# A change to a kernel

A Trainium2 kernel in raw Bass. Each change is traced through the code before it is run; then its result is given, and at the end why.

## The inputs

From the reference program:

~~~python
kernel_name = 'mk_xattn_ffn_d4_seqx_r8_503d05'
~~~

The reference program's inputs, by name, type and shape:

~~~text
x: float32 [8, 128, 128]
ctx_1024: float32 [8, 128, 128]
mask_Bx1x1xS2_if1: int32 [8, 1, 1, 128]
mask_1x1xSxS2_if1: int32 [1, 1, 128, 128]
mask_1x1xSxS2_fk0: float32 [1, 1, 128, 128]
L0_xattn_Wv: float32 [8, 8]
L0_xattn_Wk: float32 [8, 8]
L0_xattn_Wq: float32 [8, 8]
L0_xattn_Wo: float32 [128, 128]
L0_xattn_bo: float32 [128]
L0_ffn_wqkv: float32 [2, 128, 1536]
L0_ffn_q_scale: float32 [2, 64]
L0_ffn_k_scale: float32 [2, 64]
L0_ffn_wo: float32 [2, 512, 128]
L0_ffn_ln_g: float32 [2, 128]
L0_ffn_ln_b: float32 [2, 128]
L0_ffn_w1: float32 [2, 128, 682]
L0_ffn_b1: float32 [2, 682]
L0_ffn_w2: float32 [2, 341, 128]
L0_ffn_b2: float32 [2, 128]
L1_xattn_Wq: float32 [128, 128]
L1_xattn_bq: float32 [128]
L1_xattn_Wk: float32 [128, 128]
L1_xattn_bk: float32 [128]
L1_xattn_Wv: float32 [128, 128]
L1_xattn_bv: float32 [128]
L1_xattn_Wo: float32 [128, 128]
L1_xattn_bo: float32 [128]
L1_ffn_centroids: float32 [8, 128]
L1_ffn_gamma: float32 [8, 128]
L1_ffn_beta: float32 [8, 128]
L1_ffn_W1: float32 [8, 512, 128]
L1_ffn_b1: float32 [8, 512]
L1_ffn_W2: float32 [8, 128, 512]
L1_ffn_b2: float32 [8, 128]
L2_xattn_Wq: float32 [128, 128]
L2_xattn_bq: float32 [128]
L2_xattn_Wk: float32 [128, 128]
L2_xattn_bk: float32 [128]
L2_xattn_Wv: float32 [128, 128]
L2_xattn_bv: float32 [128]
L2_xattn_Wo: float32 [128, 128]
L2_xattn_bo: float32 [128]
L2_ffn_w_router: float32 [128, 32]
L2_ffn_w_gate: float32 [32, 128, 128]
L2_ffn_w_up: float32 [32, 128, 128]
L2_ffn_w_down: float32 [32, 128, 128]
L3_xattn_Wq: float32 [8, 8]
L3_xattn_Wk: float32 [8, 8]
L3_xattn_Wv: float32 [8, 8]
L3_ffn_gate_weight: float32 [8, 128]
L3_ffn_w_gate: float32 [8, 64, 128]
L3_ffn_w_up: float32 [8, 64, 128]
L3_ffn_w_down: float32 [8, 128, 64]
L3_ffn_ws_gate: float32 [128, 128]
L3_ffn_ws_up: float32 [128, 128]
L3_ffn_ws_down: float32 [128, 128]
~~~

## The kernel

This version passes the check below. Parts that the changes do not touch are left out, as marked.

~~~python
from contextlib import ExitStack
import concourse.bass as bass
from concourse import mybir
ALU = mybir.AluOpType
ACT = mybir.ActivationFunctionType
AX = mybir.AxisListType
F32 = mybir.dt.float32
I32 = mybir.dt.int32
B = 8
P = 128
T = B * P
HB = B // 2
HALF = T // 2
NX = 4
XH, XD = 16, 8
LH, LD = 8, 64
LAYERS = 2
WINDOW = 64
HID = 341
HCH = [(0, 128), (128, 128), (256, HID - 256)]
E1, F1 = 8, 512
FC1 = F1 // P
E2, C2 = 32, 40
# ... lines 24 to 29 stand in the diff
EPS = 1e-5
NEG = -float(2 ** 100)
# ... lines 32 to 34 left out
        self.sem = sem
        self.base = 0
class Core:
    def __init__(self, nc, ctx):
        self.nc = nc
        self.ctx = ctx
        self.counts = {}
        self.made = {}
    def sb(self, name, shape, dt=F32):
        return self.ctx.enter_context(self.nc.sbuf_tensor(name, shape, dt))
    def fresh(self, ctx, name, shape, dt=F32):
        self.made[name] = self.made.get(name, 0) + 1
        return ctx.enter_context(self.nc.sbuf_tensor(f"{name}_{self.made[name]}", shape, dt))
    def count(self, name):
        if name not in self.counts:
            self.counts[name] = Count(self.ctx.enter_context(self.nc.semaphore(name)))
# ... lines 51 to 59 stand in the diff
    k.std, k.rs = k.sb("std", [P, B]), k.sb("rs", [P, B])
    k.ident, k.ones, k.zeros = k.sb("ident", [P, P]), k.sb("ones", [P, HALF]), k.sb("zeros", [P, P])
    k.band, k.mask1, k.mask3 = k.sb("band", [P, P]), k.sb("mask1", [P, P]), k.sb("mask3", [P, P])
    k.negkeys = k.sb("negkeys", [P, B, P])
# ... lines 64 to 79 stand in the diff
                sp.dma_start(k.ctxT[:, 0:HALF], d["ctxT"][:, 0:HALF]).then_inc(load_v.sem, 16)
                sp.dma_start(bv[:, :], d["bv"].to_broadcast([P, NX * P])).then_inc(load_v.sem, 16)
                sp.dma_start(k.x[:, :, :], d["x"]).then_inc(load.sem, 16)
                sp.dma_start(keys_i[:, :, :], d["keys"].to_broadcast([P, B, P])).then_inc(load.sem, 16)
                sp.dma_start(mask1_i[:, :], d["mask1"]).then_inc(load.sem, 16)
# ... lines 85 to 91 stand in the diff
                a.dma_start(k.ctxT[:, HALF:T], d["ctxT"][:, HALF:T]).then_inc(load_v.sem, 16)
                a.dma_start(k.wk[:, :, :], d["wk"]).then_inc(load.sem, 16)
                a.dma_start(k.wq[:, :, :], d["wq"]).then_inc(load.sem, 16)
                a.dma_start(k.wo[:, :, :], d["wo"]).then_inc(load.sem, 16)
            @block.gpsimd
            def _(g):
# ... lines 98 to 107 left out
                g.wait_ge(made.sem, 7)
                g.affine_select(out=k.band[:, :], in_=k.band[:, :], compare_op=ALU.is_ge, fill=NEG,
                                base=WINDOW, pattern=[[1, P]], channel_multiplier=-1).then_inc(made.sem, 1)
# ... lines 111 to 124 stand in the diff
            def _(t):
                t.wait_ge(load_v.sem, 64)
# ... lines 127 to 138 stand in the diff
                v.bn_stats(k.st[:, b, :], src(b)).then_inc(stats.sem, 1)
            for b in range(B):
# ... lines 141 to 185 left out
def query_projections(k, a):
    nc, ps = k.nc, k.ps
    qready, qout = k.count("pj_qready"), k.count("pj_qout")
    units = [(g, h) for g in range(4) for h in range(2)]
    with nc.Block() as block:
        @block.tensor
        def _(t):
            for n, (g, h) in enumerate(units):
                t.matmul(ps[:, n, :], k.wq[:, a, g * P:(g + 1) * P], k.xnT[:, h * HALF:(h + 1) * HALF],
                         start=True, stop=True).then_inc(qready.sem, 1)
# ... lines 196 to 200 left out
        def _(s):
            for n in range(0, len(units), 2):
                dst, src, bias = take(n)
                s.wait_ge(qready.sem, qready.base + n + 1)
                s.activation(dst, src, ACT.Identity, bias=bias).then_inc(qout.sem, 1)
        @block.vector
        def _(v):
            for n in range(1, len(units), 2):
                dst, src, bias = take(n)
                v.wait_ge(qready.sem, qready.base + n + 1)
                v.tensor_scalar(dst, src, bias, None, ALU.add).then_inc(qout.sem, 1)
        if a < 3:
            @block.gpsimd
            def _(g):
                g.tensor_tensor(k.x[:, :, :], k.x[:, :, :],
                                k.bo[:, a, :].unsqueeze(1).to_broadcast([P, B, P]), ALU.add)
    for s in (qready, qout):
        s.base += len(units)
def over_batches(eng, step):
    step(0, 0, 0)
    step(1, 1, 1)
    with eng.Fori(0, (B - 4) // 2) as i:
        step(2 * i + 2, 0, 2)
# ... lines 224 to 230 stand in the diff
    G = 2 if local else 4
    W = LD if local else XD
    NH = 4 * G
    R = 2 if local else 4
# ... lines 235 to 240 left out
     oturned, oT_out, projected, res) = (k.count("at_" + n) for n in (
        "scored", "times", "zeroed", "top", "minus", "expd", "turned", "evac_even",
        "evac_odd", "pv", "recip", "normed", "oturned", "oT_out", "projected", "res"))
    with ExitStack() as own:
        def sb(name, shape):
            return k.fresh(own, name, shape)
# ... lines 247 to 249 left out
        ro, on, oT = sb("ro", [P, NH]), sb("on", [P, NH, W]), sb("oT", [P, CH * P])
# ... lines 251 to 267 left out
        with nc.Block() as block:
            @block.sync
            def _(sp):
                def copy(b, p):
# ... lines 272 to 274 left out
                    for r in range(R):
                        rows = slice(r * P // R, (r + 1) * P // R)
# ... lines 277 to 279 left out
                with sp.Fori(0, (B - 2) // 2) as i:
                    for p in range(2):
                        if kind == 0:
                            sp.wait_ge(top.sem, top.base + NH * (2 * i + p + 1))
# ... lines 284 to 289 stand in the diff
                    t.wait_ge(slot_in[p].sem, slot_in[p].base + copies * (8 * (b - p) + 16))
                    if not first and select:
# ... lines 292 to 294 left out
                    for c in range(g * 4 // R, (g + 1) * 4 // R):
                        at = c * R * P - g * 4 * P
# ... lines 297 to 452 left out
                def step(b, p, place):
                    if place < B - 1:
                        shift(b + 1, 1 - p)
# ... lines 456 to 504 left out
        times.base += G * B
        zeroed.base += G * B
# ... lines 507 to 520 stand in the diff
                t.transpose(ps[:, b // HB, P * (b % HB):P * (b % HB) + P], y[:, b, :],
                            k.ident[:, :]).then_inc(turned.sem, 1)
        @block.scalar
        def _(a):
            for h in range(2):
                a.wait_ge(turned.sem, turned.base + HB * (h + 1))
                dst = hT[:, h * HALF:(h + 1) * HALF].rearrange("p (b t) -> p b t", b=HB)
                src = ps[:, h, :].rearrange("p (b t) -> p b t", b=HB)
                a.activation(dst[0:P // 2], src[0:P // 2], ACT.Copy).then_inc(out.sem, 1)
                a.activation(dst[P // 2:P, :, 1:P], src[P // 2:P, :, 0:P - 1], ACT.Copy).then_inc(out.sem, 1)
    turned.base += B
    out.base += 4
def local_qkv(k, hT, wqkv, v2, tab_a, tab_b):
    nc, ps = k.nc, k.ps
    slot_in = [k.count("lq_slot0_in"), k.count("lq_slot1_in")]
    made, raw_out, v_out, squared, rotated, swapped, summed, norms, rstd, added, scaled, turned, out = (
        k.count("lq_" + n) for n in ("made", "raw_out", "v_out", "squared", "rotated", "swapped", "summed",
                                     "norms", "rstd", "added", "scaled", "turned", "out"))
    with ExitStack() as own:
        def sb(name, shape):
            return k.fresh(own, name, shape)
# ... lines 542 to 544 left out
        half = LD // 2
        with nc.Block() as block:
# ... lines 547 to 573 left out
                def step(b, p, place):
                    if place < B - 1:
                        qkv(b + 1, 1 - p, place == 0)
                    turn(b, p, place == 0)
# ... lines 578 to 604 left out
                def step(b, p, place):
                    if place < B - 1:
                        take(b + 1, 1 - p, place == 0)
                    give(b)
                    if place < B - 1:
                        norm(b + 1, 1 - p)
# ... lines 611 to 615 left out
            def _(v):
# ... lines 617 to 637 left out
                def step(b, p, place):
                    if place < B - 1:
                        rotate(b + 1, 1 - p, place == 0)
                        scale(b + 1, 1 - p)
# ... lines 642 to 645 left out
            def _(g):
# ... lines 647 to 655 left out
                def step(b, p, place):
                    if place < B - 1:
                        swap(b + 1, 1 - p, place == 0)
# ... lines 659 to 662 left out
    for s, n in ((made, 3), (raw_out, 2), (v_out, 1), (squared, 1), (rotated, 1), (swapped, 2),
                 (summed, 2), (norms, 1), (rstd, 1), (added, 1), (scaled, 1), (turned, 2), (out, 2)):
# ... lines 665 to 671 stand in the diff
        gl = k.fresh(own, "gl", [P, 2, HALF])
        uT = k.fresh(own, "uT", [P, 2, NC, HALF])
        with nc.Block() as block:
            @block.tensor
            def _(t):
                def up(n):
# ... lines 678 to 681 left out
                    for w in range(2):
                        t.matmul(ps[0:m, 2 * (n % 2) + w, :], w1[:, w * HID + o:w * HID + o + m],
                                 hT[:, h * HALF:(h + 1) * HALF], start=True, stop=True)\
                         .then_inc(made.sem, 1)
                def down(h):
                    t.wait_ge(gated.sem, gated.base + NC * (h + 1))
# ... lines 688 to 696 stand in the diff
                down(0)
                for n in range(NC + 1, 2 * NC):
                    up(n)
                down(1)
            @block.scalar
            def _(a):
                for n, (h, c) in enumerate(units):
                    m = HCH[c][1]
                    a.wait_ge(made.sem, made.base + 2 * n + 2)
                    if n >= 2:
                        a.wait_ge(gated.sem, gated.base + n - 1)
                    a.activation(gl[0:m, n % 2, :], ps[0:m, 2 * (n % 2) + 1, :], ACT.Gelu,
                                 bias=b1[0:m, 1, c:c + 1]).then_inc(gelud.sem, 1)
# ... lines 710 to 715 stand in the diff
                     .then_inc(res.sem, 1)
                for n, (h, c) in enumerate(units):
                    m = HCH[c][1]
                    v.wait_ge(gelud.sem, gelud.base + n + 1)
                    v.scalar_tensor_tensor(out=uT[0:m, h, c, :], in0=ps[0:m, 2 * (n % 2), :],
                                           scalar=b1[0:m, 0, c:c + 1], in1=gl[0:m, n % 2, :],
# ... lines 722 to 778 stand in the diff
        @block.tensor
        def _(t):
            for b in range(B):
                t.transpose(k.ps[:, 2 + b // HB, P * (b % HB):P * (b % HB) + P], hT[:, b * P:(b + 1) * P],
                            k.ident[:, :])
# ... lines 784 to 786 left out
        def _(v):
            v.tensor_tensor(k.x[:, :, :], k.x[:, :, :], y[:, :, :], ALU.add)
def route(v, done, vals, iota, top, at, first, hot):
# ... lines 790 to 796 left out
    then(v.tensor_tensor(at, vals, spread(top, e), ALU.is_equal))
    then(v.scalar_tensor_tensor(out=at, in0=at, scalar=-64.0, in1=places, op0=ALU.mult, op1=ALU.add))
    then(v.tensor_reduce(first, at, AX.X, ALU.min))
# ... lines 800 to 807 stand in the diff
    layer_norm(k, lambda b: k.x[:, b, :], k.xn, k.xnT)
    with ExitStack() as own:
# ... lines 810 to 816 stand in the diff
        w1, w2, eb = sb("w1s", [P, 2, F1]), sb("w2s", [P, 2, FC1, P]), sb("ebs", [P, 2, 2 + FC1])
        hT, r1 = sb("h1T", [P, 2, T]), sb("r1", [P, 2, FC1, HALF])
        layer_norm(k, lambda b: k.xn[:, b, :], zn, zT)
# ... lines 820 to 831 stand in the diff
                m.then_inc(scored.sem, 1)
                t.wait_ge(routed.sem, 1)
# ... lines 834 to 841 left out
            def _(v):
                v.wait_ge(scored.sem, 1)
                v.tensor_copy(sc[:, :, :], ps[:, 0, 0:B * E1].rearrange("p (b e) -> p b e", b=B))\
# ... lines 845 to 852 stand in the diff
                    v.tensor_copy(acc[:, HB * h:HB * h + HB, :],
                                  ps[:, 4 + h, :].rearrange("p (b c) -> p b c", b=HB))
            @block.scalar
            def _(a):
                a.wait_ge(routed.sem, 1)
                a.activation(alpha[:, :], top[:, :], ACT.Sigmoid).then_inc(alpha_out.sem, 1)
                for h in range(2):
                    a.wait_ge(turned.sem, HB * (h + 1))
                    a.activation(hotT[:, h * HALF:(h + 1) * HALF], ps[0:E1, 1 + h, :], ACT.Copy)\
                     .then_inc(hot_out.sem, 1)
# ... lines 863 to 879 stand in the diff
                    t.wait_ge(w_in[p].sem, 24 * (e - p) + 48)
# ... lines 881 to 902 left out
            def _(a):
                def step(e, p, place):
# ... lines 905 to 943 left out
def finish_gated(k, acc, gate):
    nc = k.nc
    gated = k.count("fg_gated")
    with nc.Block() as block:
        @block.vector
        def _(v):
            for b in range(B):
                v.scalar_tensor_tensor(out=k.xn[:, b, :], in0=acc[:, b, :], scalar=gate[:, b:b + 1],
                                       in1=k.xn[:, b, :], op0=ALU.mult, op1=ALU.add).then_inc(gated.sem, 1)
            v.wait_ge(gated.sem, gated.base + B)
            v.tensor_tensor(k.x[:, :, :], k.x[:, :, :], k.xn[:, :, :], ALU.add)
# ... lines 955 to 968 stand in the diff
        gate, slot, slot_row = sb("gate", [P, B]), sb("slot_of", [P, B]), sb("slot_row", [P, T])
# ... lines 970 to 988 stand in the diff
                    g.iota(slots_i[:, :], pattern=[[1, SLOTS]], base=0, channel_multiplier=0)\
# ... lines 990 to 994 left out
                    g.affine_select(out=tri[:, :], in_=tri[:, :], compare_op=ALU.is_gt, fill=0.0, base=0,
# ... lines 996 to 1002 stand in the diff
                    m.then_inc(scored.sem, 1)
                    t.wait_ge(iota_made.sem, 5)
                    t.wait_ge(routed.sem, 1)
                    flat = hot[:, :, :].rearrange("p b e -> p (b e)")
# ... lines 1007 to 1031 left out
                def _(v):
# ... lines 1033 to 1042 left out
                    v.tensor_tensor(pr[:, :, :], ps[:, 0, 0:B * E2].rearrange("p (b e) -> p b e", b=B),
                                    spread(top[:, :], E2), ALU.subtract).then_inc(lessed.sem, 1)
                    v.wait_ge(expd.sem, 1)
# ... lines 1046 to 1052 stand in the diff
                    v.wait_ge(counted.sem, 2)
                    for b in range(1, B):
# ... lines 1055 to 1064 left out
                    for b in range(B):
                        v.tensor_scalar(dg[:, b, :], k.ident[:, :], slot[:, b:b + 1], None, ALU.mult)\
                         .then_inc(diag.sem, 1)
# ... lines 1068 to 1118 stand in the diff
                        silu(s + 1, 1 - p)
                    a.wait_ge(down.sem, s + 1)
                    a.activation(yT[:, bass.ds(s * GB, GB)], ps[:, 4 + p, 0:GB], ACT.Copy).then_inc(y_out.sem, 1)
# ... lines 1122 to 1125 left out
            def _(v):
                def step(s, p, place):
                    v.wait_ge(silud.sem, s + 1)
                    if place > 1:
                        v.wait_ge(down.sem, s - 1)
                    v.tensor_tensor(hid[:, p, :], sg[:, p, :], ps[:, 2 * p + 1, 0:GB], ALU.mult)\
                     .then_inc(hid_made.sem, 1)
# ... lines 1133 to 1135 left out
        with nc.Block() as block:
# ... lines 1137 to 1149 left out
            def _(a):
                for n, (lo, hi) in enumerate(((0, 4), (4, 8), (8, SCH))):
                    a.wait_ge(yturned.sem, hi)
                    a.activation(ysl[:, lo:hi, :], ps[:, n, 0:(hi - lo) * P].rearrange("p (c h) -> p c h", h=P),
                                 ACT.Copy).then_inc(y_sb_out.sem, 1)
            @block.vector
            def _(v):
                for b in range(B):
                    v.wait_ge(back_made.sem, 2 * (b // 2) + 2)
                    v.scalar_tensor_tensor(out=k.xn[:, b, :], in0=ps[:, 4 + b // 2, P * (b % 2):P * (b % 2) + P],
                                           scalar=gate[:, b:b + 1], in1=k.xn[:, b, :], op0=ALU.mult,
# ... lines 1161 to 1191 stand in the diff
                m.then_inc(scored.sem, 1)
                t.wait_ge(routed.sem, 1)
# ... lines 1194 to 1206 left out
            def _(v):
                def then(m):
# ... lines 1209 to 1220 stand in the diff
                then(v.tensor_tensor(hot1[:, :, :], hot1[:, :, :], spread(top1[:, :], E3), ALU.mult))
                then(v.tensor_tensor(hot2[:, :, :], hot2[:, :, :], spread(top2[:, :], E3), ALU.mult))
                then(v.tensor_tensor(mix[:, :, :], hot1[:, :, :], hot2[:, :, :], ALU.add))
                then(v.tensor_scalar(tot[:, :], tot[:, :], ROUTED_SCALE, None, ALU.mult))
                v.tensor_tensor(mix[:, :, :], mix[:, :, :], spread(tot[:, :], E3), ALU.mult)\
                 .then_inc(routed.sem, 1)
# ... lines 1227 to 1232 stand in the diff
                        t.wait_ge(hid_made.sem, n - 1)
                    cols = slice(h * HALF, (h + 1) * HALF)
# ... lines 1235 to 1241 left out
                def downs(h):
# ... lines 1243 to 1255 left out
            def _(a):
                for n in range(2 * CH3):
                    a.wait_ge(up.sem, 2 * n + 1)
                    if n >= 2:
                        a.wait_ge(mixed.sem, n - 1)
                    a.activation(sg[:, n % 2, :], ps[:, 3 * (n % 2), :], ACT.Silu).then_inc(silud.sem, 1)
# ... lines 1262 to 1281 left out
def store(k, out):
    done = k.count("stored")
    with k.nc.Block() as block:
        @block.sync
# ... lines 1286 to 1311 stand in the diff
    out[..., 0:XD] = m.reshape(m.shape[:-1] + (4, 4, XD))
    return out.reshape(m.shape[:-1] + (4 * P,))
# ... lines 1314 to 1318 left out
def layouts(np, i):
# ... lines 1320 to 1344 left out
    w2 = np.zeros((LAYERS, nch * P, P), f)
    w2[:, 0:HID] = i["L0_ffn_w2"]
    d["w2"] = c(w2.reshape(LAYERS, nch, P, P).transpose(2, 0, 1, 3))
    b1 = np.zeros((LAYERS, 2, nch * P), f)
# ... lines 1349 to 1353 left out
    half = np.arange(0, LD, 2, dtype=f)
# ... lines 1355 to 1357 left out
    base = (half + f(0.4 * LD)) / f(1.4 * LD)
    sc = base[None] ** ((t - P // 2) / f(WINDOW // 2))[:, None]
    sc = np.concatenate([sc, sc], 1)
# ... lines 1361 to 1378 left out
    d["wu3"] = chunks(i["L3_ffn_w_up"], i["L3_ffn_ws_up"])
    down = np.concatenate([i["L3_ffn_w_down"].transpose(0, 2, 1).reshape(E3 * I3, P), i["L3_ffn_ws_down"].T])
# ... lines 1381 to 1387 stand in the diff
    from concourse.bass_utils import run_bass_kernel_spmd as _run
    nc = _bacc.Bacc("TRN2", target_bir_lowering=False, num_devices=1)
    arrays = {"in_" + n: np.ascontiguousarray(a) for n, a in
              layouts(np, {n: np.asarray(a) for n, a in inputs.items()}).items()}
# ... lines 1392 to 1396 stand in the diff
~~~

## The check

Each version is built for the chip and then run in the instruction-level simulator with its race detector on. The run must end, and the outputs must be finite and agree with the reference within bounds. A version can fail by a data race, a semaphore race, a deadlock, NaN or inf, wrong values, a read of memory that it has not written, or a refusal by the build. The simulator fills memory that was never written with NaN and refuses most reads of bytes that still belong to an earlier tile.

## Change 1, to the kernel above

~~~diff
--- before.py
+++ after.py
@@ -24,6 +24,9 @@
 SLOTS = E2 * C2
 SCH = SLOTS // P
 SPAN2 = 4
+SPANS = E2 // SPAN2
+SPANS_FIRST = 2
+SPANS_AHEAD = SPANS_FIRST + (B - 2) // 2
 E3, I3 = 8, 64
 CH3 = E3 * I3 // P + 1
 ROUTED_SCALE = 2.5
@@ -51,9 +54,7 @@
         return self.counts[name]
 def spread(ap, n):
     return ap.unsqueeze(len(ap.shape)).to_broadcast(list(ap.shape) + [n])
-def setup(k, d):
-    nc = k.nc
-    load_v, load, made = (k.count(n) for n in ("su_load_v", "su_load", "su_made"))
+def shared_memory(k):
     k.x, k.xn = k.sb("x", [P, B, P]), k.sb("xn", [P, B, P])
     k.xnT, k.ctxT = k.sb("xnT", [P, T]), k.sb("ctxT", [P, T])
     k.st, k.mv = k.sb("st", [P, B, 6]), k.sb("mv", [P, B, 2])
@@ -64,16 +65,25 @@
     k.wq, k.wk = k.sb("wq", [P, NX, 4 * P]), k.sb("wk", [P, NX, 4 * P])
     k.bqk, k.wo, k.bo = k.sb("bqk", [P, NX, 2, 4]), k.sb("wo", [P, 3, P]), k.sb("bo", [P, 3, P])
     k.v1 = k.sb("v1", [P, B, NX, XH, XD + 1])
-    k.qkT = k.sb("qkT", [P, B, 2, 4, P])
-    k.kslot = k.sb("kslot", [P, 2, 4, 4, P])
+    k.work = k.sb("work", [P, 12 * T])
+    k.qkT = k.work[:, 0:8 * T].rearrange("p (b w c t) -> p b w c t", b=B, w=2, c=4)
+    k.kslot_flat = k.work[:, 8 * T:12 * T]
+    k.kslot = k.kslot_flat.rearrange("p (s c r t) -> p s c r t", s=2, c=4, r=4)
+    k.cent, k.t1b2 = k.sb("cent", [P, E1]), k.sb("t1b2s", [E1, P])
+    k.rw, k.gw, k.sel = k.sb("rw", [P, E2]), k.sb("gw", [P, E3]), k.sb("sel", [E3, CH3 - 1, P])
+    k.iota = k.sb("iota", [P, E2])
     k.eps = k.sb("eps", [P, 1])
     k.prime, k.prime2 = k.sb("prime", [P, 1]), k.sb("prime2", [P, 1])
+def setup(k, d):
+    nc = k.nc
+    load_v, load, made = (k.count(n) for n in ("su_load_v", "su_load", "su_made"))
     with ExitStack() as own:
         def sb(name, shape, dt=F32):
             return k.fresh(own, name, shape, dt)
         wv, bv = sb("wv", [P, NX * P]), sb("bv", [P, NX * P])
         keys_i, mask1_i = sb("keys_i", [P, B, P], I32), sb("mask1_i", [P, P], I32)
         vready = k.count("su_v")
+        LOADS = 15
         with nc.Block() as block:
             @block.sync
             def _(sp):
@@ -85,7 +95,19 @@
                 sp.dma_start(k.mask3[:, :], d["mask3"]).then_inc(load.sem, 16)
                 sp.dma_start(k.bqk[:, :, :, :], d["bqk"]).then_inc(load.sem, 16)
                 sp.dma_start(k.bo[:, :, :], d["bo"].to_broadcast([P, 3, P])).then_inc(load.sem, 16)
-                sp.wait_ge(load.sem, 16 * 9)
+                sp.dma_start(k.cent[:, :], d["cent"]).then_inc(load.sem, 16)
+                sp.dma_start(k.t1b2[:, :], d["t1b2"]).then_inc(load.sem, 16)
+                sp.dma_start(k.rw[:, :], d["rw"]).then_inc(load.sem, 16)
+                sp.dma_start(k.gw[:, :], d["gw"]).then_inc(load.sem, 16)
+                sp.dma_start(k.sel[:, :, :], d["sel"]).then_inc(load.sem, 16)
+                sp.dma_start(k.iota[:, :], d["iota"].to_broadcast([P, E2])).then_inc(load.sem, 16)
+                sp.wait_ge(load.sem, 16 * LOADS)
+                for name in ("rotc", "rots", "b1", "gb"):
+                    sp.dma_start(k.lt[name][:], d[name]).then_inc(k.lt_load.sem, 16)
+                sp.dma_start(k.lt["b2"][:, :, :], d["b2"].to_broadcast([P, LAYERS, P])).then_inc(k.lt_load.sem, 16)
+                sp.dma_start(k.lt["qks"][:, :, :, :], d["qks"].to_broadcast([P, LAYERS, 2, LD]))\
+                  .then_inc(k.lt_load.sem, 16)
+                sp.dma_start(k.lt["wqkv"][:, 0], d["wqkv"][:, 0]).then_inc(k.lt_load.sem, 16)
             @block.scalar
             def _(a):
                 a.dma_start(wv[:, :], d["wv"]).then_inc(load_v.sem, 16)
@@ -111,14 +133,14 @@
             @block.vector
             def _(v):
                 v.memset(k.eps[:, :], EPS)
-                v.memset(k.kslot[:, :], 0.0)
+                v.memset(k.kslot_flat, 0.0)
                 v.wait_ge(load_v.sem, 64)
                 for b in range(B):
                     v.wait_ge(vready.sem, b + 1)
                     v.tensor_tensor(k.v1[:, b, :, :, 0:XD],
                                     k.ps[:, b, :].rearrange("p (a h e) -> p a h e", a=NX, e=XD),
                                     bv[:, :].rearrange("p (a h e) -> p a h e", a=NX, e=XD), ALU.add)
-                v.wait_ge(load.sem, 16 * 9)
+                v.wait_ge(load.sem, 16 * LOADS)
                 v.tensor_scalar(k.negkeys[:, :, :], keys_i[:, :, :], 0.0, NEG, ALU.is_equal, ALU.mult)
                 v.tensor_scalar(k.mask1[:, :], mask1_i[:, :], 0.0, NEG, ALU.is_equal, ALU.mult)
             @block.tensor
@@ -127,12 +149,17 @@
                 for b in range(B):
                     t.matmul(k.ps[:, b, :], k.ctxT[:, b * P:(b + 1) * P], wv[:, :], start=True, stop=True)\
                      .then_inc(vready.sem, 1)
-def layer_norm(k, src, dst, dst_t, gain=None, shift=None, keys_of=None):
+def layer_norm(k, src, dst, dst_t, gain=None, shift=None, keys_of=None, sync=None,
+               pool=None):
     nc, ps = k.nc, k.ps
     stats, var, std, rstd, norm, turned, out, kready, kout = (k.count("ln_" + n) for n in (
         "stats", "var", "std", "rstd", "norm", "turned", "out", "kready", "kout"))
     units = [(g, h) for g in range(4) for h in range(2)] if keys_of is not None else []
     with nc.Block() as block:
+        if sync is not None:
+            block.sync(sync)
+        if pool is not None:
+            block.gpsimd(pool)
         @block.vector
         def _(v):
             for b in range(B):
@@ -224,7 +251,7 @@
         step(2 * i + 3, 1, 2)
     step(B - 2, 0, B - 2)
     step(B - 1, 1, B - 1)
-def attention(k, kind, x, kslot, values, weights):
+def attention(k, kind, x, kslot, values, weights, during=None, after=None):
     nc, ps = k.nc, k.ps
     local, select = kind == "local", kind == 3
     project = not select
@@ -284,6 +311,10 @@
                         else:
                             sp.wait_ge(scored.sem, scored.base + G * (2 * i + p + 1))
                         copy(2 * i + 2 + p, p)
+                        if during is not None:
+                            during(sp, i, p)
+                if after is not None:
+                    after(sp)
             @block.tensor
             def _(t):
                 def score(b, p, g, first=False):
@@ -507,14 +538,19 @@
     if project:
         for s in (oturned, oT_out, projected):
             s.base += B
-def cross_attention(k, a):
-    layer_norm(k, lambda b: k.x[:, b, :], k.xn, k.xnT, keys_of=a)
+def cross_attention(k, a, sync=None, pool=None, during=None, after=None):
+    layer_norm(k, lambda b: k.x[:, b, :], k.xn, k.xnT, keys_of=a, sync=sync, pool=pool)
     query_projections(k, a)
-    attention(k, a, k.x, k.kslot, lambda b, h: k.v1[:, b, a, h, :], lambda n: k.wo[:, a, :])
-def shift_tokens(k, y, hT):
+    attention(k, a, k.x, k.kslot, lambda b, h: k.v1[:, b, a, h, :], lambda n: k.wo[:, a, :],
+              during, after)
+def shift_tokens(k, y, hT, loaded=None):
     nc, ps = k.nc, k.ps
     turned, out = k.count("sh_turned"), k.count("sh_out")
     with nc.Block() as block:
+        if loaded is not None:
+            @block.sync
+            def _(sp):
+                sp.wait_ge(loaded[0].sem, loaded[1])
         @block.tensor
         def _(t):
             for b in range(B):
@@ -665,7 +701,8 @@
         s.base += n * B
 def gated_ffn(k, y, hT, w1, b1, w2, b2):
     nc, ps = k.nc, k.ps
-    made, gelud, gated, out, res = (k.count("gf_" + n) for n in ("made", "gelud", "gated", "out", "res"))
+    made, gelud, gated, out, biased, res = (k.count("gf_" + n) for n in (
+        "made", "gelud", "gated", "out", "biased", "res"))
     NC = len(HCH)
     units = [(h, c) for h in range(2) for c in range(NC)]
     with ExitStack() as own:
@@ -688,9 +725,8 @@
                     for b in range(HB):
                         o = ps[:, 4 + h, b * P:(b + 1) * P]
                         for c, (_, m) in enumerate(HCH):
-                            t.matmul(o, uT[0:m, h, c, b * P:(b + 1) * P], w2[0:m, c, :],
-                                     start=(c == 0), stop=False)
-                        x = t.matmul(o, k.ones[0:1, 0:P], b2, start=False, stop=True)
+                            x = t.matmul(o, uT[0:m, h, c, b * P:(b + 1) * P], w2[0:m, c, :],
+                                         start=(c == 0), stop=(c == NC - 1))
                     x.then_inc(out.sem, 1)
                 for n in range(NC + 1):
                     up(n)
@@ -710,6 +746,7 @@
             @block.vector
             def _(v):
                 def residual(h):
+                    v.wait_ge(biased.sem, biased.base + 1)
                     v.wait_ge(out.sem, out.base + h + 1)
                     v.tensor_tensor(y[:, HB * h:HB * h + HB, :], y[:, HB * h:HB * h + HB, :],
                                     ps[:, 4 + h, :].rearrange("p (b c) -> p b c", b=HB), ALU.add)\
@@ -722,57 +759,65 @@
                                            op0=ALU.add, op1=ALU.mult).then_inc(gated.sem, 1)
                 residual(0)
                 residual(1)
+            @block.gpsimd
+            def _(g):
+                g.tensor_tensor(y[:, :, :], y[:, :, :], b2.unsqueeze(1).to_broadcast([P, B, P]), ALU.add)\
+                 .then_inc(biased.sem, 1)
     made.base += 4 * NC
     gelud.base += 2 * NC
     gated.base += 2 * NC
     out.base += 2
+    biased.base += 1
     res.base += 2
+def local_memory(k, ctx):
+    k.lt_load = k.count("lt_load")
+    k.lt = {name: k.fresh(ctx, "lt_" + name, shape) for name, shape in (
+        ("wqkv", [P, LAYERS, 3, LH * LD]), ("lwo", [P, LAYERS, 4, P]), ("w1", [P, LAYERS, 2 * HID]),
+        ("w2", [P, LAYERS, len(HCH), P]), ("b1", [P, LAYERS, 2, len(HCH)]), ("b2", [P, LAYERS, P]),
+        ("gb", [P, LAYERS, 2]), ("qks", [P, LAYERS, 2, LD]), ("rotc", [P, 2, LD]), ("rots", [P, 2, LD]))}
+def local_loads(k, d):
+    def after(sp):
+        for name in ("lwo", "w1", "w2"):
+            sp.dma_start(k.lt[name][:], d[name]).then_inc(k.lt_load.sem, 16)
+    return after
 def local_transformer(k, d):
-    nc, ps = k.nc, k.ps
-    load, made, tabs = k.count("lt_load"), k.count("lt_made"), k.count("lt_tabs")
+    nc, ps, lt = k.nc, k.ps, k.lt
+    last_load, cleared = k.count("lt_last_load"), k.count("lt_cleared")
     with ExitStack() as own:
         def sb(name, shape):
             return k.fresh(own, name, shape)
         y = k.xn
-        hT, v2, htok, hnT = sb("hT", [P, T]), sb("v2", [P, B, LH, LD + 1]), sb("htok", [P, B, P]), k.xnT
-        wqkv, wo = sb("wqkv", [P, LAYERS, 3, LH * LD]), sb("lwo", [P, LAYERS, 4, P])
-        w1, w2 = sb("w1", [P, LAYERS, 2 * HID]), sb("w2", [P, LAYERS, len(HCH), P])
-        b1, b2 = sb("b1", [P, LAYERS, 2, len(HCH)]), sb("b2", [1, LAYERS, P])
-        gb, qks = sb("gb", [P, LAYERS, 2]), sb("qks", [P, LAYERS, 2, LD])
-        rotc, rots = sb("rotc", [P, 2, LD]), sb("rots", [P, 2, LD])
+        hT, v2, hnT = sb("hT", [P, T]), sb("v2", [P, B, LH, LD + 1]), k.xnT
+        htok = k.work[:, 0:T].rearrange("p (b c) -> p b c", b=B)
         tab_a, tab_b = sb("tab_a", [P, LAYERS, 2, LD]), sb("tab_b", [P, LAYERS, 2, LD])
         half = LD // 2
         kslot = sb("lkslot", [P, 2, 4, 2, P])
-        with nc.Block() as block:
-            @block.sync
-            def _(sp):
-                for dst, src in ((wqkv, "wqkv"), (wo, "lwo"), (w1, "w1"), (w2, "w2"), (b1, "b1"), (b2, "b2"),
-                                 (gb, "gb"), (rotc, "rotc"), (rots, "rots")):
-                    sp.dma_start(dst[:], d[src]).then_inc(load.sem, 16)
-                sp.dma_start(qks[:, :, :, :], d["qks"].to_broadcast([P, LAYERS, 2, LD])).then_inc(load.sem, 16)
-                sp.wait_ge(load.sem, load.base + 160)
-            @block.gpsimd
-            def _(g):
-                g.memset(v2[:, :, :, LD:LD + 1], 1.0).then_inc(made.sem, 1)
-            @block.vector
-            def _(v):
-                v.memset(kslot[:, :], 0.0)
-                v.memset(hT[P // 2:P, :].rearrange("p (b t) -> p b t", b=B)[:, :, 0:1], 0.0)
-                v.wait_ge(load.sem, load.base + 160)
-                for l in range(LAYERS):
-                    v.tensor_tensor(tab_a[:, l], rotc[:, :, :], qks[:, l], ALU.mult)
-                    v.tensor_tensor(tab_b[:, l, :, 0:half], rots[:, :, 0:half], qks[:, l, :, half:LD], ALU.mult)
-                    v.tensor_tensor(tab_b[:, l, :, half:LD], rots[:, :, half:LD], qks[:, l, :, 0:half], ALU.mult)
-        layer_norm(k, lambda b: k.x[:, b, :], k.xn, k.xnT)
+        def loads(sp):
+            sp.dma_start(lt["wqkv"][:, 1], d["wqkv"][:, 1]).then_inc(last_load.sem, 16)
+            sp.wait_ge(k.lt_load.sem, 16 * 10)
+        def tables(g):
+            g.memset(v2[:, :, :, LD:LD + 1], 1.0).then_inc(cleared.sem, 1)
+            g.memset(kslot[:, :], 0.0).then_inc(cleared.sem, 1)
+            g.wait_ge(cleared.sem, 2)
+            g.memset(hT[P // 2:P, :].rearrange("p (b t) -> p b t", b=B)[:, :, 0:1], 0.0)\
+             .then_inc(cleared.sem, 1)
+            g.wait_ge(cleared.sem, 3)
+            g.wait_ge(k.lt_load.sem, 16 * 10)
+            rotc, rots, qks = lt["rotc"], lt["rots"], lt["qks"]
+            for l in range(LAYERS):
+                g.tensor_tensor(tab_a[:, l], rotc[:, :, :], qks[:, l], ALU.mult)
+                g.tensor_tensor(tab_b[:, l, :, 0:half], rots[:, :, 0:half], qks[:, l, :, half:LD], ALU.mult)
+                g.tensor_tensor(tab_b[:, l, :, half:LD], rots[:, :, half:LD], qks[:, l, :, 0:half], ALU.mult)
+        layer_norm(k, lambda b: k.x[:, b, :], k.xn, k.xnT, sync=loads, pool=tables)
         for l in range(LAYERS):
-            shift_tokens(k, y, hT)
-            local_qkv(k, hT, wqkv[:, l], v2, tab_a[:, l], tab_b[:, l])
-            attention(k, "local", y, kslot, lambda b, h: v2[:, b, h, :], lambda n: wo[:, l, n, :])
+            shift_tokens(k, y, hT, (last_load, 16) if l > 0 else None)
+            local_qkv(k, hT, lt["wqkv"][:, l], v2, tab_a[:, l], tab_b[:, l])
+            attention(k, "local", y, kslot, lambda b, h: v2[:, b, h, :], lambda n: lt["lwo"][:, l, n, :])
             shift_tokens(k, y, hT)
             turn_back(k, hT)
             layer_norm(k, lambda b: ps[:, 2 + b // HB, P * (b % HB):P * (b % HB) + P], htok, hnT,
-                       gb[:, l, 0:1], gb[:, l, 1:2])
-            gated_ffn(k, y, hnT, w1[:, l], b1[:, l], w2[:, l], b2[:, l])
+                       lt["gb"][:, l, 0:1], lt["gb"][:, l, 1:2])
+            gated_ffn(k, y, hnT, lt["w1"][:, l], lt["b1"][:, l], lt["w2"][:, l], lt["b2"][:, l, :])
         add_stream(k, y)
 def turn_back(k, hT):
     with k.nc.Block() as block:
@@ -800,8 +845,8 @@
     then(v.tensor_tensor(hot, at, spread(first, e), ALU.is_equal))
 def top1_experts(k, d):
     nc, ps = k.nc, k.ps
-    load, own_step, scored, routed, turned, hot_out, b2_made, alpha_out = (k.count("t1_" + n) for n in (
-        "load", "own_step", "scored", "routed", "turned", "hot_out", "b2_made", "alpha"))
+    own_step, scored, routed, turned, hot_out, b2_made, alpha_out = (k.count("t1_" + n) for n in (
+        "own_step", "scored", "routed", "turned", "hot_out", "b2_made", "alpha"))
     w_in = [k.count("t1_w0_in"), k.count("t1_w1_in")]
     hx, up, relu_a, relu_v, down, summed = (k.count("t1_" + n) for n in (
         "hx", "up", "relu_a", "relu_v", "down", "summed"))
@@ -810,7 +855,7 @@
         def sb(name, shape):
             return k.fresh(own, name, shape)
         zn, zT, acc = sb("zn", [P, B, P]), sb("zT", [P, T]), sb("acc", [P, B, P])
-        cent, iota, b2 = sb("cent", [P, E1]), sb("iota1", [P, E1]), sb("t1b2", [E1, P])
+        cent, iota, b2 = k.cent, k.iota[:, 0:E1], k.t1b2
         sc, at, hot = sb("sc", [P, B, E1]), sb("at", [P, B, E1]), sb("hot", [P, B, E1])
         top, first, alpha = sb("top", [P, B]), sb("first", [P, B]), sb("alpha", [P, B])
         hotT = sb("hotT", [E1, T])
@@ -820,12 +865,12 @@
         with nc.Block() as block:
             @block.sync
             def _(sp):
-                sp.dma_start(cent[:, :], d["cent"]).then_inc(load.sem, 16)
-                sp.dma_start(iota[:, :], d["iota"][:, 0:E1].to_broadcast([P, E1])).then_inc(load.sem, 16)
-                sp.dma_start(b2[:, :], d["t1b2"]).then_inc(load.sem, 16)
+                for e in range(2):
+                    sp.dma_start(w1[:, e, :], d["t1w1"][e]).then_inc(w_in[e].sem, 16)
+                    sp.dma_start(w2[:, e], d["t1w2"][e]).then_inc(w_in[e].sem, 16)
+                    sp.dma_start(eb[:, e, :], d["t1eb"][e]).then_inc(w_in[e].sem, 16)
             @block.tensor
             def _(t):
-                t.wait_ge(load.sem, 48)
                 for b in range(B):
                     m = t.matmul(ps[:, 0, b * E1:(b + 1) * E1], k.xnT[:, b * P:(b + 1) * P], cent[:, :],
                                  start=True, stop=True)
@@ -845,8 +890,7 @@
                  .then_inc(own_step.sem, 1)
                 own_step.base += 1
                 v.wait_ge(own_step.sem, own_step.base)
-                v.wait_ge(load.sem, 48)
-                route(v, own_step, sc[:, :, :], iota[:, :], top[:, :], at[:, :, :], first[:, :], hot[:, :, :])
+                route(v, own_step, sc[:, :, :], iota, top[:, :], at[:, :, :], first[:, :], hot[:, :, :])
                 v.memset(k.prime2[:, :], 0.0).then_inc(routed.sem, 1)
                 for h in range(2):
                     v.wait_ge(b2_made.sem, HB * (h + 1))
@@ -863,17 +907,14 @@
         with nc.Block() as block:
             @block.sync
             def _(sp):
-                def fetch(e, p, early):
-                    if not early:
-                        sp.wait_ge(down.sem, 2 * (e - 1))
+                def fetch(e, p):
+                    sp.wait_ge(down.sem, 2 * (e - 1))
                     sp.dma_start(w1[:, p, :], d["t1w1"][e]).then_inc(w_in[p].sem, 16)
                     sp.dma_start(w2[:, p], d["t1w2"][e]).then_inc(w_in[p].sem, 16)
                     sp.dma_start(eb[:, p, :], d["t1eb"][e]).then_inc(w_in[p].sem, 16)
-                fetch(0, 0, True)
-                fetch(1, 1, True)
                 with sp.Fori(0, (E1 - 2) // 2) as i:
-                    fetch(2 * i + 2, 0, False)
-                    fetch(2 * i + 3, 1, False)
+                    fetch(2 * i + 2, 0)
+                    fetch(2 * i + 3, 1)
             @block.tensor
             def _(t):
                 def step(e, p, place):
@@ -955,14 +996,18 @@
     gated.base += B
 def capacity_experts(k, d):
     nc, ps = k.nc, k.ps
-    load, own_step, scored, lessed, expd, routed, counted, diag, rows, rows_out = (k.count("ce_" + n) for n in (
-        "load", "own_step", "scored", "lessed", "expd", "routed", "counted", "diag", "rows", "rows_out"))
+    own_step, scored, lessed, expd, routed, counted, diag, rows, rows_out = (k.count("ce_" + n) for n in (
+        "own_step", "scored", "lessed", "expd", "routed", "counted", "diag", "rows", "rows_out"))
     iota_made, hot_made, sent = k.count("ce_iota"), k.count("ce_hot"), k.count("ce_sent")
-    w_in = [k.count("ce_w0_in"), k.count("ce_w1_in")]
+    w_in, w = k.count("ce_w_in"), k.w2x
     up, silud, hid_made, down, y_out = (k.count("ce_" + n) for n in ("up", "silud", "hid", "down", "y_out"))
     yturned, y_sb_out, back_made, combined = (k.count("ce_" + n) for n in ("yturned", "y_sb", "back", "combined"))
-    layer_norm(k, lambda b: k.x[:, b, :], k.xn, k.xnT)
-    GB = (SPAN2 * C2)
+    def loads(sp):
+        for s in range(SPANS_AHEAD, SPANS):
+            sp.dma_start(w[:, s], d["w2x"][s]).then_inc(w_in.sem, 16)
+    layer_norm(k, lambda b: k.x[:, b, :], k.xn, k.xnT, sync=loads)
+    GB = SPAN2 * C2
+    w_in_all = 16 * (SPANS_FIRST + (B - 2) + SPANS - SPANS_AHEAD)
     with ExitStack() as own:
         def sb(name, shape, dt=F32, ctx=own):
             return k.fresh(ctx, name, shape, dt)
@@ -970,19 +1015,16 @@
         bufT, yT = sb("bufT", [P, SLOTS]), sb("yT", [P, SLOTS])
         mine = sb("mine", [P, SCH])
         with ExitStack() as early:
-            rw, iota, tri = sb("rw", [P, E2], ctx=early), sb("iota2", [P, E2], ctx=early), sb("tri", [P, P], ctx=early)
+            rw, iota, tri = k.rw, k.iota, sb("tri", [P, P], ctx=early)
             slots_i, slots_f = sb("slots_i", [P, SLOTS], I32, early), sb("slots_f", [P, SLOTS], ctx=early)
             mine_i = sb("mine_i", [P, SCH], I32, early)
             pr, at, hot = (sb(n, [P, B, E2], ctx=early) for n in ("pr", "at2", "hot2"))
-            base, dg = sb("base", [P, B, E2], ctx=early), sb("dg", [P, B, P], ctx=early)
+            base = sb("base", [P, B, E2], ctx=early)
+            dg = k.work[:, B * SLOTS:B * SLOTS + T].rearrange("p (b t) -> p b t", b=B)
             top, rsum, first, pos, eid, over = (sb(n, [P, B], ctx=early) for n in (
                 "top2", "rsum", "first2", "pos", "eid", "over"))
-            send = sb("send", [P, B, SLOTS], ctx=early)
+            send = k.work[:, 0:B * SLOTS].rearrange("p (b s) -> p b s", b=B)
             with nc.Block() as block:
-                @block.sync
-                def _(sp):
-                    sp.dma_start(rw[:, :], d["rw"]).then_inc(load.sem, 16)
-                    sp.dma_start(iota[:, :], d["iota"].to_broadcast([P, E2])).then_inc(load.sem, 16)
                 @block.gpsimd
                 def _(g):
                     g.memset(tri[:, :], 1.0).then_inc(iota_made.sem, 1)
@@ -996,7 +1038,6 @@
                                     pattern=[[1, P]], channel_multiplier=-1).then_inc(iota_made.sem, 1)
                 @block.tensor
                 def _(t):
-                    t.wait_ge(load.sem, 32)
                     for b in range(B):
                         m = t.matmul(ps[:, 0, b * E2:(b + 1) * E2], k.xnT[:, b * P:(b + 1) * P], rw[:, :],
                                      start=True, stop=True)
@@ -1046,7 +1087,6 @@
                     then(v.tensor_reduce(rsum[:, :], pr[:, :, :], AX.X, ALU.add))
                     then(v.reciprocal(rsum[:, :], rsum[:, :]))
                     then(v.tensor_tensor(pr[:, :, :], pr[:, :, :], spread(rsum[:, :], E2), ALU.mult))
-                    v.wait_ge(load.sem, 32)
                     route(v, own_step, pr[:, :, :], iota[:, :], gate[:, :], at[:, :, :], first[:, :],
                           hot[:, :, :])
                     v.memset(k.prime2[:, :], 0.0).then_inc(routed.sem, 1)
@@ -1068,51 +1108,38 @@
                     for b in range(B):
                         v.tensor_scalar(send[:, b, :], slots_f[:, :], slot[:, b:b + 1], None, ALU.is_equal)\
                          .then_inc(hot_made.sem, 1)
-        back = sb("back", [P, SCH, T])
-        w = sb("w2x", [P, 2, 3, SPAN2, P])
+        back = k.work[:, 0:SCH * T].rearrange("p (c t) -> p c t", c=SCH)
+        ysl = k.work[:, SCH * T:SCH * T + SLOTS].rearrange("p (c h) -> p c h", c=SCH)
         sg, hid = sb("sg", [P, 2, GB]), sb("hid", [P, 2, GB])
-        ysl = sb("ysl", [P, SCH, P])
         with nc.Block() as block:
-            @block.sync
-            def _(sp):
-                def fetch(s, p, early):
-                    if not early:
-                        sp.wait_ge(down.sem, s - 1)
-                    sp.dma_start(w[:, p], d["w2x"][s]).then_inc(w_in[p].sem, 16)
-                fetch(0, 0, True)
-                fetch(1, 1, True)
-                with sp.Fori(0, (B - 2) // 2) as i:
-                    fetch(2 * i + 2, 0, False)
-                    fetch(2 * i + 3, 1, False)
             @block.tensor
             def _(t):
-                def ups(s, p, early):
-                    t.wait_ge(w_in[p].sem, 8 * (s - p) + 16)
-                    if not early:
+                t.wait_ge(w_in.sem, w_in_all)
+                def ups(s):
+                    if s > 1:
                         t.wait_ge(hid_made.sem, s - 1)
-                    for q in range(SPAN2):
-                        for n in range(2):
-                            t.matmul(ps[:, 2 * p + n, q * C2:(q + 1) * C2], w[:, p, n, q, :],
-                                     bufT[:, bass.ds(s * GB + q * C2, C2)], start=True, stop=True)\
-                             .then_inc(up.sem, 1)
-                def downs(s, p, place):
+                    for n in range(2):
+                        for q in range(SPAN2):
+                            m = t.matmul(ps[:, 2 * (s % 2) + n, q * C2:(q + 1) * C2], w[:, s, n, q, :],
+                                         bufT[:, s * GB + q * C2:s * GB + (q + 1) * C2], start=True, stop=True)
+                        m.then_inc(up.sem, 1)
+                def downs(s):
                     t.wait_ge(hid_made.sem, s + 1)
-                    if place > 1:
+                    if s > 1:
                         t.wait_ge(y_out.sem, s - 1)
                     for q in range(SPAN2):
-                        m = t.matmul(ps[:, 4 + p, q * C2:(q + 1) * C2], w[:, p, 2, q, :],
-                                     hid[:, p, q * C2:(q + 1) * C2], start=True, stop=True)
+                        m = t.matmul(ps[:, 4 + s % 2, q * C2:(q + 1) * C2], w[:, s, 2, q, :],
+                                     hid[:, s % 2, q * C2:(q + 1) * C2], start=True, stop=True)
                     m.then_inc(down.sem, 1)
-                def step(s, p, place):
-                    if place < B - 1:
-                        ups(s + 1, 1 - p, place == 0)
-                    downs(s, p, place)
-                ups(0, 0, True)
-                over_batches(t, step)
+                ups(0)
+                for s in range(1, SPANS):
+                    ups(s)
+                    downs(s - 1)
+                downs(SPANS - 1)
             @block.scalar
             def _(a):
                 def silu(s, p):
-                    a.wait_ge(up.sem, 2 * SPAN2 * (s + 1))
+                    a.wait_ge(up.sem, 2 * (s + 1))
                     a.activation(sg[:, p, :], ps[:, 2 * p, 0:GB], ACT.Silu).then_inc(silud.sem, 1)
                 def step(s, p, place):
                     if place < B - 1:
@@ -1161,31 +1188,43 @@
                                            op1=ALU.add).then_inc(combined.sem, 1)
                     v.wait_ge(combined.sem, b + 1)
                     v.tensor_tensor(k.x[:, b, :], k.x[:, b, :], k.xn[:, b, :], ALU.add)
+def capacity_loads(k, d, ctx):
+    k.w2x = k.fresh(ctx, "w2x", [P, SPANS, 3, SPAN2, P])
+    w_in = k.count("ce_w_in")
+    flat = k.w2x[:, :, :, :, :].rearrange("p s w q f -> p s (w q f)")
+    source = d["w2x"].rearrange("s p w q f -> s p (w q f)")
+    half = 3 * SPAN2 * P // 2
+    def first(sp):
+        for s in range(SPANS_FIRST):
+            sp.dma_start(flat[:, s, :], source[s]).then_inc(w_in.sem, 16)
+    def during(sp, i, p):
+        cols = slice(p * half, (p + 1) * half)
+        sp.dma_start(flat[:, bass.ds(SPANS_FIRST + i, 1), cols],
+                     source[bass.ds(SPANS_FIRST + i, 1), :, cols].rearrange("s p f -> p s f"))\
+          .then_inc(w_in.sem, 16)
+    return first, during
 def top2_experts(k, d):
     nc, ps = k.nc, k.ps
     load, own_step, scored, sig, routed, cturned, cT_out, mixed, up, silud, hid_made, out = (
         k.count("t2_" + n) for n in ("load", "own_step", "scored", "sig", "routed", "cturned", "cT_out",
                                      "mixed", "up", "silud", "hid", "out"))
-    layer_norm(k, lambda b: k.x[:, b, :], k.xn, k.xnT)
     units = [(h, c) for h in range(2) for c in range(CH3)]
+    gw, iota, sel = k.gw, k.iota[:, 0:E3], k.sel
     with ExitStack() as own:
         def sb(name, shape):
             return k.fresh(own, name, shape)
-        gw, iota, sel = sb("gw", [P, E3]), sb("iota3", [P, E3]), sb("sel", [E3, CH3 - 1, P])
         wg, wu, wd = (sb(n, [P, CH3, P]) for n in ("wg3", "wu3", "wd3"))
+        def loads(sp):
+            for dst, src in ((wg, "wg3"), (wu, "wu3"), (wd, "wd3")):
+                sp.dma_start(dst[:], d[src]).then_inc(load.sem, 16)
+        layer_norm(k, lambda b: k.x[:, b, :], k.xn, k.xnT, sync=loads)
         sc, at, hot1, hot2, mix = (sb(n, [P, B, E3]) for n in ("sc3", "at3", "hot31", "hot32", "mix"))
         top1, top2, first, tot = (sb(n, [P, B]) for n in ("top31", "top32", "first3", "tot"))
         cT, sg, uu, hid = sb("cT", [E3, T]), sb("sg3", [P, 2, HALF]), sb("uu", [P, 2, HALF]), \
             sb("hid3", [P, 2, CH3, HALF])
         with nc.Block() as block:
-            @block.sync
-            def _(sp):
-                for dst, src in ((gw, "gw"), (sel, "sel"), (wg, "wg3"), (wu, "wu3"), (wd, "wd3")):
-                    sp.dma_start(dst[:], d[src]).then_inc(load.sem, 16)
-                sp.dma_start(iota[:, :], d["iota"][:, 0:E3].to_broadcast([P, E3])).then_inc(load.sem, 16)
             @block.tensor
             def _(t):
-                t.wait_ge(load.sem, 96)
                 for b in range(B):
                     m = t.matmul(ps[:, 0, b * E3:(b + 1) * E3], k.xnT[:, b * P:(b + 1) * P], gw[:, :],
                                  start=True, stop=True)
@@ -1209,12 +1248,11 @@
                     m.then_inc(own_step.sem, 1)
                     own_step.base += 1
                     v.wait_ge(own_step.sem, own_step.base)
-                v.wait_ge(load.sem, 96)
                 v.wait_ge(sig.sem, 1)
-                route(v, own_step, sc[:, :, :], iota[:, :], top1[:, :], at[:, :, :], first[:, :], hot1[:, :, :])
+                route(v, own_step, sc[:, :, :], iota, top1[:, :], at[:, :, :], first[:, :], hot1[:, :, :])
                 then(v.scalar_tensor_tensor(out=sc[:, :, :], in0=hot1[:, :, :], scalar=-4.0, in1=sc[:, :, :],
                                             op0=ALU.mult, op1=ALU.add))
-                route(v, own_step, sc[:, :, :], iota[:, :], top2[:, :], at[:, :, :], first[:, :], hot2[:, :, :])
+                route(v, own_step, sc[:, :, :], iota, top2[:, :], at[:, :, :], first[:, :], hot2[:, :, :])
                 then(v.tensor_tensor(tot[:, :], top1[:, :], top2[:, :], ALU.add))
                 then(v.tensor_scalar(tot[:, :], tot[:, :], 1e-20, None, ALU.add))
                 then(v.reciprocal(tot[:, :], tot[:, :]))
@@ -1227,6 +1265,7 @@
         with nc.Block() as block:
             @block.tensor
             def _(t):
+                t.wait_ge(load.sem, 16 * 3)
                 def ups(n):
                     h, c = units[n]
                     if n >= 2:
@@ -1286,26 +1325,24 @@
         def _(sp):
             sp.dma_start(out.rearrange("b t d -> t b d"), k.x[:, :, :]).then_inc(done.sem, 16)
             sp.wait_ge(done.sem, 16)
-def build(nc, d, out, stages=8):
+def build(nc, d, out):
     with ExitStack() as ctx:
         k = Core(nc, ctx)
         k.ps = ctx.enter_context(nc.psum_tensor("ps", [P, 8, 512], F32))
-        setup(k, d)
-        cross_attention(k, 0)
-        if stages > 1:
+        shared_memory(k)
+        with ExitStack() as local:
+            local_memory(k, local)
+            setup(k, d)
+            cross_attention(k, 0, after=local_loads(k, d))
             local_transformer(k, d)
-        if stages > 2:
-            cross_attention(k, 1)
-        if stages > 3:
-            top1_experts(k, d)
-        if stages > 4:
-            cross_attention(k, 2)
-        if stages > 5:
+        cross_attention(k, 1)
+        top1_experts(k, d)
+        with ExitStack() as capacity:
+            first, during = capacity_loads(k, d, capacity)
+            cross_attention(k, 2, sync=first, during=during)
             capacity_experts(k, d)
-        if stages > 6:
-            cross_attention(k, 3)
-        if stages > 7:
-            top2_experts(k, d)
+        cross_attention(k, 3, pool=lambda g: g.memset(k.kslot_flat, 0.0))
+        top2_experts(k, d)
         store(k, out)
 def heads_apart(np, m):
     out = np.zeros(m.shape[:-1] + (4, 4, 32), m.dtype)
@@ -1381,7 +1418,6 @@
     d["wd3"] = c(down.reshape(CH3, P, P).transpose(1, 0, 2))
     d["sel"] = c(np.repeat(np.eye(E3, dtype=f), I3, 1).reshape(E3, CH3 - 1, P))
     return d
-STAGES = 8
 def kernel(**inputs):
     import numpy as np
     import concourse.bacc as _bacc
@@ -1392,5 +1428,5 @@
     d = {n[3:]: nc.dram_tensor(n, a.shape, mybir.dt.from_np(a.dtype), kind="ExternalInput").ap()
          for n, a in arrays.items()}
     out = nc.dram_tensor("out_0", (B, P, P), F32, kind="ExternalOutput").ap()
-    build(nc, d, out, STAGES)
+    build(nc, d, out)
     return _run(nc, [arrays], core_ids=[0]).results[0]["out_0"]
~~~

### Trace

1. The hunks in order:
   - Constants: SPANS=8, SPANS_FIRST=2, SPANS_AHEAD=5.
   - `shared_memory`: `k.work` [P,12T] holds `qkT`, `kslot`; resident `cent`, `t1b2`, `rw`, `gw`, `sel`, `iota`.
   - `setup`: LOADS=15, seven `lt_load` DMAs, flat `kslot` memset.
   - `layer_norm`: sync and pool hooks.
   - `attention`, `cross_attention`: `during`, `after`.
   - `shift_tokens`: a sync wait.
   - `gated_ffn`: the b2 matmul becomes a GPSIMD add, `biased`.
   - `local_transformer`: early weights, `htok` in `work`, GPSIMD clears and tables.
   - `top1_experts`: first fetches move to block one.
   - `capacity_experts`: all of `w2x` resident, `up` counts 2 per span, `send`, `dg`, `back`, `ysl` in `work`.
   - `top2_experts`: weights load during `layer_norm`.
   - `build`: scopes, `kslot` cleared before layer 3.

2. `setup`. Does 16*15 match `load`? Sync sends x, keys, mask1, mask3, bqk, bo, which is 6; scalar sends wk, wq, wo; six are new: cent, t1b2, rw, gw, sel, iota. 6+3+6=15, so 240. Sync and vector both wait for the full 240, so partial DMA counts do not matter. `load_v` keeps four DMAs and 64. All six tables are then in place before the first block ends, which covers the removed waits in `top1_experts`, `capacity_experts` and for `gw`, `sel`, `iota`.

3. `lt_load`. Setup issues rotc, rots, b1, gb, b2, qks and `wqkv[:, 0]`, which is 7. `after` issues lwo, w1, w2, giving 10. `loads` does `sp.wait_ge(k.lt_load.sem, 16 * 10)`, the exact total; GPSIMD waits for the same value before reading rotc, rots and qks. Other readers come in later blocks, after sync has waited. `wqkv[:, 1]` has its own semaphore, waited at 16 in `shift_tokens` when l=1, one block before `local_qkv` reads it. Layer 0 reads only slice 0, a disjoint range. `k.lt` is allocated before `setup(k, d)` and outlives its DMAs. Closed.

4. The GPSIMD hook in the local `layer_norm`. `tables` clears the ones column of `v2`, `lkslot` and the column of `hT`, with waits at 2 and 3, then writes `tab_a` and `tab_b` from [P,2,64] and [P,2,32] operands. All are SBUF, so GPSIMD's lack of PSUM access is not touched. Their first readers are in `local_qkv` and `attention`, after the block. The visible part of `layer_norm` has no GPSIMD body; lines 141 to 185 are left out.

5. `work` aliases. `qkT` is 8*2*4*128=8192=8T floats; `kslot` is 2*4*4*128=4096=4T. Does `htok` at 0:T overwrite live `qkT`? It is written by the `layer_norm` after `attention`, and the next `local_qkv` writes `qkT` afterwards. It does not reach 8T, so the zeros in `kslot` survive for layers 1 and 2. `send` covers 0:10240 and `dg` 10240:11264, so both overwrite `kslot` in `capacity_experts`. Do stale values reach cross attention 3? `pool=lambda g: g.memset(k.kslot_flat, 0.0)` runs in its `layer_norm` block, before `attention` copies keys in. `back` 0:10240 and `ysl` 10240:11520 fit in 12288 and come in blocks after `send` and `dg`. Closed by that memset.

6. `gated_ffn`. GPSIMD adds b2 to y in place and increments `biased` once. `residual` waits for `biased.base + 1` before its read and write of y, and the base rises by 1. The matmuls read `hT`=xnT and `uT`, not y. The accumulation now has stop at c=2 and start at c=0, so each 128-column group still starts cleanly; groups run one after another on TensorE, so clearing the bank's bits does not harm finished data. `b2` is now broadcast to 128 partitions by the DMA, as the GPSIMD operand needs.

7. `top1_experts`. Slots 0 and 1 each receive 3 DMAs, 48, in block one. `24 * (e - p) + 48` gives 48 for e=0 and e=1, 96 for e=2 and e=3, 192 for e=6 and e=7. `fetch(2, 0)` waits for down>=2, `fetch(7, 1)` for down>=12, as before. Closed.

8. `w2x` loads. `first` sends spans 0 and 1. `during` runs i=0..2, p=0,1: columns 0:768 and 768:1536 of spans 2, 3, 4. `loads` sends 5, 6, 7. DMAs: 2+6+3=11, so 176. `w_in_all`=16*(2+6+8-5)=176. One wait, at the full total, so there is no partial-count hazard of the kind the Trainium skill describes on its DMA page. Source and destination are both P x 1 x 768 after the rearrange, and spans are written once each. The region earlier belonged to `top1_experts`, whose weight DMAs were all awaited.

9. Span pipeline. Each n now increments `up` once after four matmuls; these finish in program order per the TensorE page. `silu(s)` waits for 2*(s+1), so both banks are written. Span 0: up=2, silu reads bank 0, vector reads bank 1. PE goes on to `ups(1)` in banks 2 and 3, then `downs(0)` waits hid_made>=1. Span 2: waits hid_made>=1 before reusing banks 0 and 1. Span 7: waits hid_made>=6, that is span 5. `downs(7)` waits y_out>=6, span 5, before bank 5. Scalar's `silu(s + 1)` comes before its wait for down s+1, and PE issues `ups(s+1)` before `downs(s)`, so no cycle arises. `sg` reuse: scalar has waited down>=s, which implies hid of span s-1. Vector and PE never meet in a bank. Closed.

10. `top2_experts`. Three DMAs, 48, waited by TensorE at the start of block two, the only reader of wg, wu, wd. `gw`, `sel` and `iota` come from setup. Correct.

11. Space, bytes per partition.
   - Resident: x to ctxT 16384; statistics 320; ident, ones, zeros, masks, negkeys 8704; wq and wk 16384; bqk, wo, bo 3200; v1 18432; work 49152; new tables 2880; small 12. Total 115468.
   - `capacity_experts` adds w2x 49152; slot_row, bufT, yT 14336; tri 512; slots 10240; pr, at, hot, base 4096; gate, slot, mine and the rest about 340. Total about 194144, against about 208 KiB. About 18 KiB is left.
   - Local: lt 28048, own 30976, total 174492, leaving about 38,300; `gl` and `uT` take 16384. Against the old local phase, `htok` saves 4096 and the new tables cost 2880.
   - Cross attention 2 beside `w2x` leaves about 48,200 for its own buffers. Lines 247 to 249, which size most of them, are left out, so this total cannot be formed.

12. Semaphore number. New: last_load, cleared, biased, one w_in. Gone: lt_made, lt_tabs, t1_load, ce_load, two w_in. The count falls.

13. Weighing. No printed line gives a race, a hang or a wrong value. The riskiest new access is the reuse of `kslot` bytes by `send`, `dg` and `back`, closed by the GPSIMD memset before layer 3. The remaining doubt is space in cross attention 2. The forecast is a pass, with a build refusal as the main alternative.

Verdict before the run: it passes the check (chance of passing: 77 in 100).

### Result

The version passed the check.

## Why change 1 passed

A near version failed with a data race:

~~~text
RaceCondition: Serialization hazard (Pool instruction with Q7 core 4 writing SBUF partitions 64-79 then Pool instruction with Q7 core 0 writing SBUF partitions 64-79): the earlier instruction is Pool instruction #49 and engine Pool is only synchronized with Pool instructions through #47 when the current instruction issues; two Q7 cores both reading, or both writing, the same 16 SBUF partitions at the same time can corrupt data and hang the Pool engine (seen on trn2 hardware). Make the Pool engine wait for the earlier instruction's completion before it issues the current one.
Earlier instruction:
[cut]
~~~

From that version to this one:

~~~diff
--- before.py
+++ after.py
@@ -783,5 +783,5 @@
 def local_transformer(k, d):
     nc, ps, lt = k.nc, k.ps, k.lt
-    last_load = k.count("lt_last_load")
+    last_load, cleared = k.count("lt_last_load"), k.count("lt_cleared")
     with ExitStack() as own:
         def sb(name, shape):
@@ -797,7 +797,10 @@
             sp.wait_ge(k.lt_load.sem, 16 * 10)
         def tables(g):
-            g.memset(v2[:, :, :, LD:LD + 1], 1.0)
-            g.memset(kslot[:, :], 0.0)
-            g.memset(hT[P // 2:P, :].rearrange("p (b t) -> p b t", b=B)[:, :, 0:1], 0.0)
+            g.memset(v2[:, :, :, LD:LD + 1], 1.0).then_inc(cleared.sem, 1)
+            g.memset(kslot[:, :], 0.0).then_inc(cleared.sem, 1)
+            g.wait_ge(cleared.sem, 2)
+            g.memset(hT[P // 2:P, :].rearrange("p (b t) -> p b t", b=B)[:, :, 0:1], 0.0)\
+             .then_inc(cleared.sem, 1)
+            g.wait_ge(cleared.sem, 3)
             g.wait_ge(k.lt_load.sem, 16 * 10)
             rotc, rots, qks = lt["rotc"], lt["rots"], lt["qks"]
~~~

The change puts three clears on the Pool engine in `tables`, the one of `v2` having been there already and the other two coming from the vector engine, and they do not all start at the same partition. `v2` and `kslot` start at partition 0, so core 4 writes partitions 64-79. `hT[P // 2:P, :]` starts at 64, and cores are counted from there, so core 0 writes 64-79. The clears touch different tensors; the clash is over partitions, not bytes.

Program order does not settle this. The Trainium skill's GPSIMD page says consecutive Pool instructions are no barrier between cores. The rule that decides the case comes from the message: two cores must not both write the same 16 partitions unless the earlier instruction's completion has been awaited.

The near version had no wait between the clears. Its message, core 4 then core 0 on 64-79, with instruction #49 not covered by synchronization through #47, likely names the `kslot` clear followed by the `hT` clear. Here both earlier clears increment `cleared`, and `g.wait_ge(cleared.sem, 2)` orders them first.

`g.wait_ge(cleared.sem, 3)` guards the reverse switch, since the `tab_a` and `tab_b` instructions start at partition 0 again. The `lt_load` wait counts only DMAs. What happens without that second wait is not run.

On a chip. No chip run of this version is shown, and a pass in the simulator leaves that open.

The trace in hindsight. The recounted totals hold: 15 loads (240), 176 for `w2x`, 115468 resident bytes and about 18 KiB spare.

Step 4 met the deciding lines, "with waits at 2 and 3", but never said what those waits prevent; it tested only operands and first readers. Step 13 then ranked reuse of `kslot` bytes as riskiest, while the near version's run points to the partition-64 clear. The pass was therefore forecast without closing the real risk.

The result settles the space doubt of step 11 for cross attention 2, which rested on left-out lines, as did step 4's view of `layer_norm`.

To carry over. When work moves to the Pool engine, compare the start partitions of neighbouring instructions. Where they differ and the ranges that both write, or both read, overlap, check that a completion wait or an explicit drain separates them, even for unrelated tensors.
